# A change to a kernel

A Trainium2 kernel in raw Bass. Each change is traced through the code before it is run; then its result is given, and at the end why.

## The inputs

From the reference program:

~~~python
kernel_name = 'mk_flamingo_gated_d4_seqx_r8_f85d6c'
~~~

The reference program's inputs, by name, type and shape:

~~~text
x: float32 [128, 64, 128]
ctx_1024: float32 [128, 64, 128]
g_xattn: float32 [4]
g_ffn: float32 [4]
L0_xattn_gamma_x: float32 [128]
L0_xattn_beta_x: float32 [128]
L0_xattn_gamma_l: float32 [128]
L0_xattn_beta_l: float32 [128]
L0_xattn_Wq: float32 [128, 512]
L0_xattn_Wkv: float32 [128, 1024]
L0_xattn_Wo: float32 [512, 128]
L0_ffn_gate_w: float32 [8, 128]
L0_ffn_We: float32 [8, 128, 128]
L1_xattn_ln1_g: float32 [128]
L1_xattn_ln1_b: float32 [128]
L1_xattn_ln2_g: float32 [128]
L1_xattn_ln2_b: float32 [128]
L1_xattn_Wq: float32 [128, 128]
L1_xattn_Wk: float32 [128, 128]
L1_xattn_Wv: float32 [128, 128]
L1_xattn_Wfc: float32 [128, 128]
L1_ffn_W_fc: float32 [512, 128]
L1_ffn_W_proj: float32 [128, 512]
L2_xattn_Wk: float32 [128, 128]
L2_xattn_Wv: float32 [128, 128]
L2_xattn_bv: float32 [128]
L2_xattn_Wq: float32 [128, 128]
L2_xattn_bq: float32 [128]
L2_xattn_Wo: float32 [128, 128]
L2_xattn_bo: float32 [128]
L2_ffn_Wr: float32 [128, 8]
L2_ffn_br: float32 [8]
L2_ffn_W1: float32 [8, 128, 192]
L2_ffn_b1: float32 [8, 192]
L2_ffn_W2: float32 [8, 192, 128]
L2_ffn_b2: float32 [8, 128]
L3_xattn_WQ: float32 [128, 128]
L3_xattn_WK: float32 [128, 128]
L3_xattn_WV: float32 [128, 128]
L3_ffn_w_gate: float32 [384, 128]
L3_ffn_w_up: float32 [384, 128]
L3_ffn_w_down: float32 [128, 384]
~~~

## The kernel

This version passes the check below. Parts that the changes do not touch are left out, as marked.

~~~python
from contextlib import ExitStack
import concourse.bass as bass
from concourse import mybir
ALU = mybir.AluOpType
ACT = mybir.ActivationFunctionType
AX = mybir.AxisListType
F32 = mybir.dt.float32
I16 = mybir.dt.int16
U16 = mybir.dt.uint16
U32 = mybir.dt.uint32
P = 128
SEQ = 64
D = 128
PAIR = P // SEQ
EPS = 1e-5
EXPERTS = 8
GROUP = 4
GCOLS = GROUP * P
# ... lines 19 to 21 left out
HPAIRS = H0 // 2
VW = HD0 + 1
H1, HD1 = 16, 8
FF1 = 512
SPIKE_STEPS, BETA = 5, 0.9
HID2 = 192
CHUNKS2 = EXPERTS * HID2 // P
FF3 = 384
# ... lines 30 to 36 stand in the diff
    def __init__(self, idx, par):
        self.idx, self.par = idx, par
    def has(self, k):
        return not isinstance(self.idx, int) or self.idx >= k
    def back(self, k):
        return Tile(self.idx - k, (self.par - k) % 2)
class Signal:
    def __init__(self, sem, per=1, base=0):
        self.sem, self.per, self.base = sem, per, base
# ... lines 46 to 52 left out
    def at(self, t):
        return self.sems[t.par]
# ... lines 55 to 57 left out
        for sem in self.sems:
# ... lines 59 to 62 left out
class Kit:
    def __init__(self, nc, ctx, args, out):
        self.nc, self.ctx, self.a, self.out = nc, ctx, args, out
        self.T = args["x"].shape[0] // PAIR
        self.psum = ctx.enter_context(nc.psum_tensor("banks", [P, 8, 512], F32))
        self.x = self.sb("x_tiles", [P, self.T, D])
        self.konst = self.sb("konst", [P, C_END])
        self.arena = self.sb("arena", [P, 30720])
        self.taken, self.fronts, self.sems, self.counted = 0, {}, {}, {}
        self.ident = self.konst[:, C_IDENT:C_IDENT + P]
# ... lines 73 to 93 left out
        sem, base = self.shared_sem(name)
# ... lines 95 to 98 left out
    def transfers(self, n, name, per=1):
        (even, base), (odd, _) = (self.shared_sem(name + side) for side in ("_even", "_odd"))
# ... lines 101 to 105 left out
    def take(self, cols):
        a = self.arena[:, self.taken:self.taken + cols]
        self.taken += cols
        assert self.taken <= 30720, self.taken
        return a
# ... lines 111 to 121 left out
def tile_rstd(k, f, pool, t, slot, twice):
# ... lines 123 to 127 left out
    pool.tensor_tensor(k.rstd[:, slot, 0:1], k.ve[:, slot, 0:1], k.konst[:, C_MHALF:C_MHALF + 1],
                       ALU.pow).then_inc(f["rstd_ready"].sem, 1)
def tile_xhat(k, f, dve, t, slot, out=None):
    dve.wait_ge(*f["rstd_ready"](t))
    dve.tensor_scalar(k.xh[:, slot, :] if out is None else out, k.x[:, t.idx, :], k.mv[:, slot, 0, 0:1],
                      k.rstd[:, slot, 0:1], ALU.subtract, ALU.mult).then_inc(f["xhat_ready"].sem, 1)
# ... lines 134 to 139 left out
def prepare(k):
    nc, a, ps = k.nc, k.a, k.psum
# ... lines 142 to 150 left out
    k.w1a = sb("w1a", [P, 4, D])
# ... lines 152 to 173 left out
    turned, turned_sb, folded, folded_sb = (k.sem(n) for n in ("turned", "turned_sb", "folded", "folded_sb"))
    wkv = a["L0_xattn_Wkv"]
    loads = [
# ... lines 177 to 221 left out
    def all_loaded(eng):
        eng.wait_ge(loaded, 16 * len(loads))
    def scalar(act):
# ... lines 225 to 229 left out
        act.activation(k.spike_gate[:, :], k.gates[:, 5:6], ACT.Copy, scale=1.0 / SPIKE_STEPS).then_inc(gates_ready, 1)
        act.wait_ge(turned, 1)
        for dst, src in ((k.wfc1[:, :], ps[:, 0, :]), (k.wpr1[:, :, :].rearrange("p c d -> p (c d)"), ps[:, 1, :]),
                         (woT, ps[:, 2, 0:D]), (k.wg0[:, :], ps[:, 2, 2 * D:2 * D + EXPERTS]),
                         (k.b1c[:, :], ps[:, 2, 3 * D:3 * D + CHUNKS2])):
            act.activation(dst, src, ACT.Copy).then_inc(turned_sb, 1)
        act.wait_ge(gates_ready, 1)
        act.activation(k.B[1][:, :], ps[:, 2, D:2 * D], ACT.Copy, scale=k.gates[:, 3:4]).then_inc(turned_sb, 1)
        act.wait_ge(turned, 2)
        for i, w in enumerate((k.wup3, k.wgt3, k.wdn3)):
            act.activation(w[:, :, :].rearrange("p c d -> p (c d)"), ps[:, 3 + i, 0:3 * D], ACT.Copy).then_inc(turned_sb, 1)
        act.wait_ge(folded, 1)
        act.activation(k.A[0][:, :], ps[:, 6, 0:D], ACT.Copy).then_inc(folded_sb, 1)
        act.activation(k.A[1][:, :], ps[:, 6, D:2 * D], ACT.Copy).then_inc(folded_sb, 1)
        act.activation(k.bqk[:, :], ps[:, 6, 2 * D:2 * D + 1], ACT.Copy).then_inc(folded_sb, 1)
        act.wait_ge(folded, 2)
        act.activation(k.B[0][:, :], ps[:, 7, 0:D], ACT.Copy, scale=k.gates[:, 2:3]).then_inc(folded_sb, 1)
        act.activation(k.bout[:, :], ps[:, 7, D:2 * D], ACT.Copy, scale=k.gates[:, 2:3]).then_inc(folded_sb, 1)
    def vector(dve):
        all_loaded(dve)
        dve.tensor_scalar(bv_wide, k.konst[:, C_ONES:C_ONES + P], bcol[:, 0:1], None, ALU.mult).then_inc(built, 1)
        blocks = [P, 3, 12, BLOCK]
        dve.tensor_reduce(q_max, q_raw, AX.X, ALU.max, apply_absolute_value=True).then_inc(dequant, 1)
# ... lines 253 to 266 left out
    def tensor(pe):
# ... lines 268 to 275 left out
        pe.transpose(ps[:, 2, 3 * D:3 * D + CHUNKS2], b1_raw[0:CHUNKS2, :],
                     k.konst[0:CHUNKS2, C_IDENT:C_IDENT + CHUNKS2]).then_inc(turned, 1)
# ... lines 278 to 285 left out
        mm.then_inc(turned, 1)
# ... lines 287 to 301 left out
def attention0(k, no):
    nc, ps, T = k.nc, k.psum, k.T
# ... lines 304 to 306 left out
    two = lambda n: [k.take(n) for _ in range(2)]
# ... lines 308 to 314 left out
    V = [v.rearrange("p (b h e) -> p b h e", b=PAIR, e=VW) for v in two(PAIR * H0 * VW)]
    mx = k.take(2 * HPAIRS)
    prob = k.take(2 * 512).rearrange("p (o n) -> p o n", o=2)
    probT = k.take(2 * 512).rearrange("p (o c n) -> p o c n", o=2, c=HPAIRS)
# ... lines 319 to 326 left out
    preset = k.sem("L0_preset")
# ... lines 328 to 332 left out
        def body(at):
            if t := at(3):
                if t.has(2):
                    sp.wait_ge(*f["xT_psum"](t.back(2)))
                sp.dma_start(cin[t.par], ctx_dram[t.idx]).then_inc(ctx_loaded.at(t), 16)
            if t := at(1):
                sp.wait_ge(*s["z_ready"](t))
                sp.dma_start(k.z1T_dram[t.idx], z1o[t.par]).then_inc(k.z1T_stored.at(t), 16)
                sp.wait_ge(*s["ctxT_sb"](t))
                sp.dma_start(k.ctxT_dram[t.idx], cto[t.par]).then_inc(k.ctxT_stored.at(t), 16)
                sp.wait_ge(*s["kc"](t))
                if t.has(1):
                    sp.wait_ge(*s["ksin"](t.back(1)))
                for r in range(0, P, 32):
                    sp.dma_start(kr[r:r + 32, :], kc[r ^ 32:(r ^ 32) + 32, :]).then_inc(swapped.at(t), 16)
# ... lines 348 to 353 left out
        def body(at):
            if t := at(2):
                sl = t.par
                pool.wait_ge(*f["aggr"](t))
                k.hold(pool)
                pool.tensor_scalar(k.ve[:, sl, 0:1], k.mv[:, sl, 0, 1:2], 1.0 + EPS, EPS * EPS, ALU.mult, ALU.add)
                pool.tensor_scalar(k.ve[:, sl, 1:2], k.mv[:, sl, 1, 1:2], 1.0, EPS, ALU.mult, ALU.add)\
                    .then_inc(f["vareps"].sem, 1)
                pool.wait_ge(*f["vareps"](t))
                pool.tensor_tensor(k.rstd[:, sl, :], k.ve[:, sl, :],
                                   k.konst[:, C_MHALF:C_MHALF + 2], ALU.pow).then_inc(f["rstd_ready"].sem, 1)
# ... lines 365 to 378 left out
                mm.then_inc(s["s_psum"].sem, 1)
# ... lines 380 to 394 left out
                    mm.then_inc(s["k_psum"].sem, 1)
# ... lines 396 to 425 left out
                    mm.then_inc(s["pt_psum"].sem, 1)
# ... lines 427 to 474 left out
                    dve.tensor_reduce(m, sc, AX.X, ALU.max).then_inc(s["smax"].sem, 1)
# ... lines 476 to 478 left out
                        .then_inc(s["sshift"].sem, 1)
# ... lines 480 to 513 left out
    def scalar(act):
        k.ready(act)
        def body(at):
            def weights(o):
                if t := at(0):
                    act.wait_ge(*s["sshift"](t, o + 1))
                    act.activation(prob[:, o], prob[:, o], ACT.Exp, scale=HD0 ** -0.5).then_inc(s["prob"].sem, 1)
# ... lines 521 to 536 left out
                act.activation(QT.rearrange("p c b i -> p (c b i)"), ps[:, 3, :], ACT.Copy).then_inc(s["q_sb"].sem, 1)
# ... lines 538 to 546 left out
                        .then_inc(s["pt_sb"].sem, 1)
# ... lines 548 to 556 left out
class Route:
# ... lines 558 to 566 left out
    def run(self, dve, g):
        k, wide = self.k, [P, GROUP, EXPERTS]
# ... lines 569 to 581 left out
def group_front(k, f, xTg, bank, twice=False):
# ... lines 583 to 616 left out
    def act_part(act, g):
        act.wait_ge(*f["xT_psum"](g))
        act.activation(xTg[g.par], k.psum[:, bank, :], ACT.Copy).then_inc(f["xT_sb"].sem, 1)
# ... lines 620 to 624 left out
class Combine:
# ... lines 626 to 631 left out
    def scalar(self, act, g, j, coef, bank):
# ... lines 633 to 636 left out
        for i, e in enumerate(self.experts[1]):
            act.activation(self.scaled[t.par][:, i * D:(i + 1) * D], self.k.psum[:, bank, i * D:(i + 1) * D],
                           ACT.Copy, scale=coef[:, j, e:e + 1]).then_inc(s["scaled"].sem, 1)
# ... lines 640 to 673 left out
def experts0(k, no):
    ps, G = k.psum, k.T // GROUP
# ... lines 676 to 691 left out
    XT, LOGITS, COEFT, OUT = 0, 1, 2, 3
# ... lines 693 to 696 left out
    d_front, p_front, t_front, _ = group_front(k, f, None, XT)
    wide = [P, GROUP, EXPERTS]
# ... lines 699 to 702 left out
        def body(at):
            if g := at(2):
                sp.wait_ge(*s["ct_sb"](g))
                sp.dma_start(coef_dram[g.idx], coefT[g.par][0:COLS, :]).then_inc(coef_stored.at(g), 16)
                sp.wait_ge(*coef_stored(g))
                if g.has(2):
                    sp.wait_ge(*s["scaled"](g.back(2)))
                sp.dma_start(spread[g.par].rearrange("p e j n -> p j e n"),
                             coef_dram[g.idx].rearrange("(j e) n -> j e n", j=GROUP).partition_broadcast(P))\
                    .then_inc(coef_spread.at(g), 16)
        unrolled(G, 2, 0, body)
    def gpsimd(pool):
        def body(at):
            if g := at(4):
                if g.has(1):
                    pool.wait_ge(*f["xhat_ready"](sub(g.back(1), GROUP - 1)))
                p_front(pool, g)
        unrolled(G, 4, 0, body)
    def tensor(pe):
# ... lines 722 to 731 left out
        def body(at):
# ... lines 733 to 742 left out
            if g := at(2):
# ... lines 744 to 746 left out
                pe.transpose(ps[0:COLS, COEFT, 0:P], coef[g.par], k.ident).then_inc(s["ct_psum"].sem, 1)
# ... lines 748 to 750 left out
            if g := at(4):
# ... lines 752 to 754 left out
                for j in range(GROUP):
                    mm = pe.transpose(ps[:, XT, j * P:(j + 1) * P], k.xh[:, j, :], k.ident)
                mm.then_inc(f["xT_psum"].sem, 1)
        unrolled(G, 4, 0, body)
    def vector(dve):
        def top_two(g):
# ... lines 761 to 768 left out
            dve.tensor_tensor(gap, route.best[:, :, 1], route.best[:, :, 0], ALU.subtract).then_inc(s["gap"].sem, 1)
        def coefficients(g):
            dve.wait_ge(*s["share"](g))
            dve.wait_ge(*route.done(g))
            dve.tensor_tensor(part, hit, share.unsqueeze(3).broadcast_to([P, 2, GROUP, EXPERTS]), ALU.mult)\
# ... lines 774 to 788 left out
        def body(at):
            old, nxt, far, new = at(-1), at(1), at(3), at(4)
            if new:
                for j in range(GROUP):
                    d_front.stats(dve, new, j)
                d_front.aggr(dve, new)
            if old:
                dve.wait_ge(*s["out_psum"](old))
                dve.scalar_tensor_tensor(out=rows_of(old), in0=ps[:, OUT + old.par, :], scalar=k.gates[:, 4:5],
                                         in1=rows_of(old), op0=ALU.mult, op1=ALU.add)\
                    .then_inc(f["x_updated"].sem, GROUP)
            if far:
                top_two(far)
            if new:
                dve.wait_ge(*f["rstd_ready"](sub(new, GROUP - 1)))
                if new.has(1):
                    dve.wait_ge(*f["xhat_ready"](sub(new.back(1), GROUP - 1)))
                dve.scalar_tensor_tensor(out=shift, in0=k.mv[:, :, 0, 0], scalar=-1.0, in1=k.rstd[:, :, 0],
                                         op0=ALU.mult, op1=ALU.mult).then_inc(s["shift"].sem, 1)
            if nxt:
                weigh(nxt, 0, 3)
            if far:
                coefficients(far)
            if nxt:
                weigh(nxt, 3, EXPERTS)
        unrolled(G, 4, 1, body)
    def scalar(act):
        def body(at):
            if g := at(3):
                act.wait_ge(*s["gap"](g))
                if g.has(1):
                    act.wait_ge(*s["part"](g.back(1)))
                for n in range(2):
                    act.activation(share[:, n], gap, ACT.Sigmoid, scale=2.0 * n - 1.0).then_inc(s["share"].sem, 1)
            if g := at(2):
                act.wait_ge(*s["ct_psum"](g))
                if g.has(2):
                    act.wait_ge(*coef_stored(g.back(2)))
                act.activation(coefT[g.par][0:COLS, :], ps[0:COLS, COEFT, 0:P], ACT.Copy).then_inc(s["ct_sb"].sem, 1)
            if g := at(4):
                act.wait_ge(*s["shift"](g))
                if g.has(1):
                    act.wait_ge(*f["xT_psum"](g.back(1)))
                for j in range(GROUP):
                    act.activation(k.xh[:, j, :], k.x[:, g.idx * GROUP + j, :], ACT.Identity, scale=k.rstd[:, j, 0:1],
                                   bias=shift[:, j:j + 1]).then_inc(f["xhat_ready"].sem, 1)
                act.wait_ge(*f["xT_psum"](g))
                if g.has(LIVE):
                    act.wait_ge(*s["scaled"](g.back(LIVE)))
                act.activation(xT[g.idx % LIVE], ps[:, XT, :], ACT.Copy).then_inc(f["xT_sb"].sem, 1)
        unrolled(G, 4, 0, body)
    return dict(sync=sync, gpsimd=gpsimd, tensor=tensor, vector=vector, scalar=scalar)
def attention1(k, no):
    ps, T = k.psum, k.T
    f = k.front(no)
# ... lines 844 to 856 stand in the diff
    rec = k.take(H1)
# ... lines 858 to 866 stand in the diff
                if t.has(2):
                    sp.wait_ge(*s["vq_psum"](t.back(2)))
                for u in range(2):
                    sp.dma_start(zs[t.par][:, :, u, :], k.z1T_dram[t.idx].rearrange("p (b i) -> p b i", b=PAIR))\
# ... lines 871 to 908 stand in the diff
                    pe.wait_ge(*s["zt"](at(1)))
                for n in range(2):
                    pe.wait_ge(*s["pt_sb"](t, n + 1))
                    for c in range(4):
                        for b in range(PAIR):
# ... lines 914 to 946 stand in the diff
                    pe.wait_ge(*f["x_updated"](t.back(1)))
                pe.transpose(ps[:, 0, 0:D], on, k.ident).then_inc(s["ot_psum"].sem, 1)
            if t := at(2):
                pe.wait_ge(*f["xhat_ready"](t))
                if t.has(3):
                    pe.wait_ge(*s["onorm"](t.back(3)))
# ... lines 953 to 967 stand in the diff
            if t := at(3):
                dve.bn_stats(k.st[:, t.par, 0, :], k.x[:, t.idx, :]).then_inc(f["stats"].sem, 1)
            if t := at(0):
                shift(t, 0)
                maxima(t, 1)
            if t := at(3):
                dve.wait_ge(*f["stats"](t))
                k.hold(dve)
# ... lines 976 to 978 left out
            heads = ps[:, 7, 0:H1 * NV].rearrange("p (n e) -> p n e", e=NV)
            if t := at(-1):
                dve.wait_ge(*s["av"](t))
                dve.reciprocal(rec, heads[:, :, HD1]).then_inc(s["recip"].sem, 1)
            if t := at(-2):
                dve.wait_ge(*s["out_psum"](t))
                dve.scalar_tensor_tensor(out=k.x[:, t.idx, :], in0=ps[:, 0, D:2 * D], scalar=k.gates[:, 1:2],
                                         in1=k.x[:, t.idx, :], op0=ALU.mult, op1=ALU.add)\
                    .then_inc(f["x_updated"].sem, 1)
            if t := at(-1):
                dve.wait_ge(*s["recip"](t))
# ... lines 990 to 1027 stand in the diff
            if t := at(2):
                act.wait_ge(*f["xT_psum"](t))
                act.activation(zt[t.par], ps[:, 7, 3 * D:4 * D], ACT.Identity, scale=k.aff[:, 6:7],
                               bias=k.aff[:, 7:8]).then_inc(s["zt"].sem, 1)
        steps(act, T, 2, 1, body)
    return dict(sync=sync, gpsimd=gpsimd, tensor=tensor, vector=vector, scalar=scalar)
def spike_thresholds():
    import numpy as np
    def count(bits):
        y = np.array([bits], np.int32).view(np.float32)
        mem, fired = np.zeros_like(y), 0
        for _ in range(SPIKE_STEPS):
            mem = np.float32(BETA) * mem + y - (mem > 1).astype(np.float32)
            fired += int(mem[0] > 1)
        return fired
    at = lambda v: int(np.array([v], np.float32).view(np.int32)[0])
    edges = []
    for n in range(SPIKE_STEPS):
# ... lines 1046 to 1049 left out
        edges.append(float(np.array([low], np.int32).view(np.float32)[0]))
    return edges
def spiking1(k, no):
    ps, G = k.psum, k.T // GROUP
# ... lines 1054 to 1056 left out
    xTg = [k.take(GCOLS) for _ in range(2)]
    relu = k.take(NC * GCOLS).rearrange("p (c n) -> p c n", c=NC)
    sq = [v.rearrange("p (c n) -> p c n", c=NC) for v in (k.take(NC * GCOLS) for _ in range(2))]
    count = [k.take(GCOLS) for _ in range(2)]
# ... lines 1061 to 1065 left out
        def body(at):
            if g := at(3):
                p_front(pool, g)
        steps(pool, G, 3, 0, body)
    def tensor(pe):
        def body(at):
            if g := at(2):
                t_front(pe, g)
            if g := at(1):
                pe.wait_ge(*f["xT_sb"](g))
                for c in range(NC):
                    if g.has(1):
                        pe.wait_ge(*s["relu"](g.back(1), c + 1))
                    pe.matmul(ps[:, 1 + c, :], k.wfc1[:, c * P:(c + 1) * P], xTg[g.par], start=True, stop=True)\
                        .then_inc(s["h_psum"].sem, 1)
            if g := at(0):
                if g.has(2):
                    pe.wait_ge(*s["count"](g.back(2)))
                for j in range(GROUP):
                    for c in range(NC):
                        if j == 0:
                            pe.wait_ge(*s["sq"](g, c + 1))
                        mm = pe.matmul(ps[:, Y + g.par, j * P:(j + 1) * P], sq[g.par][:, c, j * P:(j + 1) * P],
                                       k.wpr1[:, c, :], start=c == 0, stop=c == NC - 1)
                mm.then_inc(s["y_psum"].sem, 1)
# ... lines 1091 to 1108 left out
        def body(at):
            g, new = at(-1), at(3)
            for n in range(GROUP):
                if new:
                    d_front.stats(dve, new, n)
                if g:
                    fired(g, n)
            if new:
                d_front.aggr(dve, new)
            if g:
                fired(g, SPIKE_STEPS - 1)
            if new:
                for j in range(GROUP):
                    d_front.xhat(dve, new, j)
            if g:
                update(g)
        steps(dve, G, 3, 1, body)
    def scalar(act):
        def body(at):
            if g := at(2):
                a_front(act, g)
            if g := at(1):
                for c in range(NC):
                    act.wait_ge(*s["h_psum"](g, c + 1))
                    if g.has(1):
                        act.wait_ge(*s["sq"](g.back(1), c + 1))
                    act.activation(relu[:, c, :], ps[:, 1 + c, :], ACT.Relu).then_inc(s["relu"].sem, 1)
                for c in range(NC):
                    act.wait_ge(*s["relu"](g, c + 1))
                    if c == 0 and g.has(2):
                        act.wait_ge(*s["y_psum"](g.back(2)))
                    act.activation(sq[g.par][:, c, :], relu[:, c, :], ACT.Square).then_inc(s["sq"].sem, 1)
# ... lines 1141 to 1145 left out
def context_attention(layer):
    biased, masked = layer == 2, layer == 3
    SCALE = D ** -0.5
    LEAD = 5
    def stage(k, no):
        ps, G = k.psum, k.T // GROUP
        f = k.front(no)
        f.update(k.sigs(G, dict(xT_psum=1, xT_sb=1)))
        k.stage_memory()
        two = lambda n: [k.take(n) for _ in range(2)]
        by_tile = lambda v: v.rearrange("p (j n) -> p j n", j=GROUP)
        xh, xT, qT, pT = two(GCOLS), two(GCOLS), two(GCOLS), two(GCOLS)
        cT = two(GCOLS)
        VS = D + 1
        vb = [by_tile(k.take(GROUP * VS)) for _ in range(3)]
        prob = [by_tile(v) for v in two(GCOLS)]
        sm, shifted = by_tile(k.take(GROUP * SEQ)), [by_tile(v) for v in two(GROUP * SEQ)]
        xb = two(GCOLS)
        mx, rec = two(GROUP), k.take(GROUP)
        A, B = k.A[layer - 2], k.B[layer - 2]
        XT, Q, S, V, PT, OUT = 0, 1, 2, 3, 4, 5
        HALF = GROUP // 2
# ... lines 1168 to 1171 left out
        preset = k.sem(f"A{layer}_preset")
        cT_loaded = k.transfers(G, "cT_loaded")
        ctxT_dram = k.ctxT_dram.rearrange("(n j) p i -> n p j i", j=GROUP)
        d_front, p_front, _, _ = group_front(k, f, None, XT)
        def sync(sp):
            def body(at):
                if g := at(4):
                    if g.has(2):
                        sp.wait_ge(*s["s_psum"](g.back(2)))
                        sp.wait_ge(*s["v_psum"](g.back(2)))
                    sp.dma_start(by_tile(cT[g.par]), ctxT_dram[g.idx]).then_inc(cT_loaded.at(g), 16)
            unrolled(G, 4, 0, body)
        def gpsimd(pool):
            for n in range(2):
                pool.memset(prob[n], 0.0).then_inc(preset, 1)
            for n in range(3):
                pool.memset(vb[n][:, :, D:VS], 1.0).then_inc(preset, 1)
            def body(at):
                if g := at(LEAD):
                    p_front(pool, g)
                if biased and (g := at(0)):
                    if g.has(2):
                        pool.wait_ge(*f["x_updated"](sub(g.back(2), GROUP - 1)))
                        k.hold(pool)
                    pool.tensor_tensor(by_tile(xb[g.par]), k.x[:, g.idx * GROUP:(g.idx + 1) * GROUP, :],
                                       k.bout[:, :].unsqueeze(1).broadcast_to([P, GROUP, D]), ALU.add)\
                        .then_inc(s["biased"].sem, 1)
            unrolled(G, LEAD, 0, body)
        def tensor(pe):
            pe.wait_ge(preset, 5)
            def body(at):
                if g := at(2):
                    pe.wait_ge(*s["q_sb"](g))
                    pe.wait_ge(*cT_loaded(g))
                    if g.has(1):
                        pe.wait_ge(*s["masked" if masked else "sshift"](g.back(1)))
# ... lines 1208 to 1212 left out
                    mm.then_inc(s["s_psum"].sem, 1)
                if g := at(3):
                    pe.wait_ge(*f["xT_sb"](g))
                    if g.has(1):
                        pe.wait_ge(*s["q_sb"](g.back(1)))
# ... lines 1218 to 1232 left out
                if g := at(1):
                    pe.wait_ge(*s["prob"](g))
                    if g.has(1):
                        pe.wait_ge(*s["pt_sb"](g.back(1)))
                    for j in range(GROUP):
                        mm = pe.transpose(ps[:, PT, j * P:(j + 1) * P], prob[g.par][:, j], k.ident)
                    mm.then_inc(s["pt_psum"].sem, 1)
                if g := at(0):
                    pe.wait_ge(*s["pt_sb"](g))
                    pe.wait_ge(*s["v_sb"](g))
                    for j in range(GROUP):
                        if g.has(1) and j % HALF == 0:
                            pe.wait_ge(*f["x_updated"](sub(g.back(1), j + HALF - 1)))
# ... lines 1246 to 1250 left out
        def vector(dve):
            def update(g):
                for h in range(2):
                    dve.wait_ge(*s["out_psum"](g, h + 1))
                    sums = ps[:, OUT + h, 0:HALF * VS].rearrange("p (j n) -> p j n", n=VS)[:, :, D]
                    dve.reciprocal(rec[:, h * HALF:(h + 1) * HALF], sums).then_inc(s["recip"].sem, 1)
                if biased:
                    dve.wait_ge(*s["biased"](g))
                for j in range(GROUP):
                    if j % HALF == 0:
                        dve.wait_ge(*s["recip"](g, j // HALF + 1))
# ... lines 1262 to 1267 left out
            def softmax(g):
                dve.wait_ge(*s["s_psum"](g))
                src = by_tile(ps[:, S, 0:GROUP * SEQ])
                if masked:
                    dve.tensor_tensor(sm, src, k.konst[:, C_CAUSAL:C_CAUSAL + SEQ].unsqueeze(1)
                                      .broadcast_to([P, GROUP, SEQ]), ALU.mult).then_inc(s["masked"].sem, 1)
                    dve.wait_ge(*s["masked"](g))
                    src = sm
                dve.tensor_reduce(mx[g.par], src, AX.X, ALU.max).then_inc(s["smax"].sem, 1)
                dve.wait_ge(*s["smax"](g))
                if g.has(2):
                    dve.wait_ge(*s["prob"](g.back(2)))
                dve.tensor_tensor(shifted[g.par], src, mx[g.par].unsqueeze(2).broadcast_to([P, GROUP, SEQ]),
                                  ALU.subtract).then_inc(s["sshift"].sem, 1)
            def body(at):
                new, now, old = at(LEAD), at(2), at(-1)
                if new:
                    for j in range(GROUP):
                        d_front.stats(dve, new, j)
                    d_front.aggr(dve, new)
                if old:
                    update(old)
                if now:
                    softmax(now)
                if new:
                    if new.has(2):
                        dve.wait_ge(*f["xT_psum"](new.back(2)))
                    for j in range(GROUP):
                        tile_xhat(k, f, dve, sub(new, j), j, out=xh[new.par][:, j * D:(j + 1) * D])
            unrolled(G, LEAD, 1, body)
        def scalar(act):
            act.wait_ge(preset, 5)
            def body(at):
# ... lines 1301 to 1306 left out
                            .then_inc(s["q_sb"].sem, 1)
                    else:
                        act.activation(qT[g.par], ps[:, Q, :], ACT.Copy).then_inc(s["q_sb"].sem, 1)
# ... lines 1310 to 1319 left out
                if g := at(2):
# ... lines 1321 to 1323 left out
                    for b in range(PAIR):
                        rows = slice(64 * b, 64 * b + 64)
                        act.activation(prob[g.par][rows, :, b * SEQ:(b + 1) * SEQ], shifted[g.par][rows], ACT.Exp,
                                       scale=SCALE).then_inc(s["prob"].sem, 1)
# ... lines 1328 to 1331 left out
                    act.activation(pT[g.par], ps[:, PT, :], ACT.Copy).then_inc(s["pt_sb"].sem, 1)
# ... lines 1333 to 1335 left out
def experts2(k, no):
    ps, G = k.psum, k.T // GROUP
# ... lines 1338 to 1345 left out
    smax, ssum, srec = k.take(GROUP), k.take(GROUP), k.take(GROUP)
    coefT = k.take(GCOLS)
    HALF = P // 2
    SCALED = 2 * EXPERTS
    XT, LOGITS, COEFT, HID, NHID, OUT = 0, 1, 2, 3, 3, 6
# ... lines 1351 to 1356 left out
    wide = [P, GROUP, EXPERTS]
# ... lines 1358 to 1360 left out
        def body(at):
            if g := at(2):
                sp.wait_ge(*s["ct_sb"](g))
                sp.dma_start(coef_dram[g.idx], coefT[0:EXPERTS, :]).then_inc(coef_stored.at(g), 16)
                sp.wait_ge(*coef_stored(g))
                if g.has(2):
                    sp.wait_ge(*s["scaled"](g.back(2)))
                sp.dma_start(wide_coef[g.par].rearrange("p e n -> p (e n)"),
                             coef_dram[g.idx].rearrange("e n -> (e n)").partition_broadcast(P))\
                    .then_inc(coef_spread.at(g), 16)
        steps(sp, G, 2, 0, body)
    def gpsimd(pool):
        def body(at):
            if g := at(3):
                p_front(pool, g)
# ... lines 1376 to 1427 left out
    def vector(dve):
        def scores(g):
            dve.wait_ge(*s["l_psum"](g))
            dve.tensor_tensor(score, ps[:, LOGITS, 0:GROUP * EXPERTS].rearrange("p (j e) -> p j e", j=GROUP),
                              k.br2[:, :].unsqueeze(1).broadcast_to(wide), ALU.add).then_inc(s["score"].sem, 1)
            dve.wait_ge(*s["score"](g))
            dve.tensor_reduce(smax, score, AX.X, ALU.max).then_inc(s["smax"].sem, 1)
            dve.wait_ge(*s["smax"](g))
            dve.tensor_tensor(shifted, score, smax.unsqueeze(2).broadcast_to(wide), ALU.subtract)\
                .then_inc(s["shifted"].sem, 1)
# ... lines 1438 to 1501 left out
        def body(at):
            nxt, far = at(1), at(2)
            for q in range(GROUP):
                if nxt:
                    hidden_out(nxt, 3 * q)
                if far and q == 0:
                    act.wait_ge(*s["shifted"](far))
                    act.activation(expd, shifted, ACT.Exp).then_inc(s["expd"].sem, 1)
                if far and q == 2:
                    act.wait_ge(*s["ct_psum"](far))
                    if far.has(1):
                        act.wait_ge(*coef_stored(far.back(1)))
                        act.wait_ge(*s["b2_psum"](far.back(1)))
                    act.activation(coefT[0:EXPERTS, :], ps[0:EXPERTS, COEFT, :], ACT.Copy).then_inc(s["ct_sb"].sem, 1)
            if at(3):
                a_front(act, at(3))
        steps(act, G, 3, 0, body)
    return dict(sync=sync, gpsimd=gpsimd, tensor=tensor, vector=vector, scalar=scalar)
def quantised3(k, no):
    ps, T, G = k.psum, k.T, k.T // GROUP
# ... lines 1522 to 1542 left out
    local, wide = sb("local_max", [P, 2]), sb("wide_max", [2, P])
    top = sb("top_max", [2, 1])
    scale = {n: sb(f"scale_{n}", [P, w]) for n, w in dict(x=1, ug=2, gs=1, o=1).items()}
# ... lines 1546 to 1555 left out
    d_front, p_front, _, _ = group_front(k, f, None, 0)
# ... lines 1557 to 1647 left out
    def vector(dve):
# ... lines 1649 to 1671 left out
        def first(at):
            if g := at(0):
                for n in range(2 * CHUNKS3):
                    dve.wait_ge(*s["p_psum"](g, n + 1))
                    k.hold(dve)
                    dve.tensor_reduce(ugmax[:, n // CHUNKS3, g.idx, n % CHUNKS3:n % CHUNKS3 + 1], ps[:, 1 + n, :],
                                      AX.X, ALU.max, apply_absolute_value=True).then_inc(s["pmax"].sem, 1)
            if g := at(2):
# ... lines 1680 to 1685 left out
                dve.tensor_scalar(xd[:, :], xq[:, :], scale["x"][:, :], None, ALU.mult).then_inc(s["xd"].sem, 1)
# ... lines 1687 to 1705 left out
        dve.tensor_scalar(sprod[:, :], scale["gs"][:, :], scale["ug"][:, 0:1], 1.0 / QSIG, ALU.mult, ALU.mult)\
# ... lines 1707 to 1711 left out
        def third(at):
# ... lines 1713 to 1717 left out
            if g := at(0):
                dve.wait_ge(*s["prod"](g))
                k.hold(dve)
                dve.tensor_reduce(omax[:, bass.ds(g.idx, 1)], prod[g.par], AX.X, ALU.max, apply_absolute_value=True)\
# ... lines 1722 to 1725 left out
        dve.tensor_scalar(down[:, :], scale["o"][:, :], k.gates[:, 7:8], None, ALU.mult).then_inc(final, 1)
# ... lines 1727 to 1738 left out
    def scalar(act):
        def normalise(at):
            if g := at(1):
                act.wait_ge(*s["shift"](g))
                for j in range(GROUP):
                    act.activation(xhs[:, g.idx, j * P:(j + 1) * P], k.x[:, sub(g, j).idx, :], ACT.Identity,
                                   scale=affine[:, g.par, 0, j:j + 1],
# ... lines 1746 to 1748 left out
        def first(at):
            if g := at(1):
                act.wait_ge(*s["t_psum"](g))
                k.hold(act)
                act.activation(xdT[:, g.idx, :], ps[:, 0, :], ACT.Copy).then_inc(s["xdT"].sem, 1)
        steps(act, G, 1, 0, first)
        scale_known(act, "ug")
        def second(at):
            if g := at(0):
                for c in range(CHUNKS3):
                    act.wait_ge(*s["c_psum"](g, c + 1))
                    k.hold(act)
                    act.activation(upq[:, g.idx, c * GCOLS:(c + 1) * GCOLS], ps[:, 1 + c, :], ACT.Copy,
                                   scale=inv["ug"][:, 0:1]).then_inc(s["upq"].sem, 1)
                if g.has(2):
                    act.wait_ge(*s["gs"](g.back(2)))
                for c in range(CHUNKS3):
                    act.wait_ge(*s["c_psum"](g, CHUNKS3 + c + 1))
                    act.activation(gq[g.par][:, c * GCOLS:(c + 1) * GCOLS], ps[:, 1 + CHUNKS3 + c, :], ACT.Copy,
                                   scale=inv["ug"][:, 1:2]).then_inc(s["gq"].sem, 1)
                act.wait_ge(*s["gq"](g))
                act.activation(sig[g.par], gq[g.par], ACT.Sigmoid, scale=scale["ug"][:, 1:2]).then_inc(s["sig"].sem, 1)
# ... lines 1771 to 1774 left out
        def third(at):
            if g := at(0):
                act.wait_ge(*gs_loaded(g))
                k.hold(act)
                act.activation(gq2[:, g.idx, :], gin[g.par], ACT.Copy, scale=inv["gs"][:, :])\
# ... lines 1780 to 1782 left out
        def last(at):
            if g := at(0):
# ... lines 1785 to 1787 left out
                act.activation(of[g.par], oq, ACT.Copy).then_inc(s["of"].sem, 1)
            if g := at(1):
# ... lines 1790 to 1792 left out
                act.activation(oq, oprod, ACT.Copy, scale=inv["o"][:, :]).then_inc(s["oq"].sem, 1)
# ... lines 1794 to 1796 left out
def flamingo(nc, args, out, last=8):
    with ExitStack() as ctx:
# ... lines 1799 to 1803 left out
        ov = out.rearrange("(t b) s d -> (b s) t d", b=PAIR)
# ... lines 1805 to 1813 left out
        def _(sp):
# ... lines 1815 to 1824 left out
        def _(pool):
            run(pool, "gpsimd")
        @block.tensor
        def _(pe):
            run(pe, "tensor")
        @block.vector
        def _(dve):
            run(dve, "vector")
        @block.scalar
        def _(act):
            run(act, "scalar")
def shape_constants():
    import numpy as np
    c = np.zeros((P, C_END), np.float32)
    c[:, C_IDENT:C_IDENT + P] = np.eye(P)
    freq = (np.float32(1.0) / np.float32(10000.0) ** (np.arange(0, HD0, 2, dtype=np.float32) / np.float32(HD0)))
    theta = np.arange(SEQ, dtype=np.float32)[:, None] * freq.astype(np.float32)[None, :]
    angles = np.concatenate([theta, theta] * 2, axis=1).T
    c[:, C_COS:C_COS + SEQ], c[:, C_SIN:C_SIN + SEQ] = np.cos(angles), np.sin(angles)
# ... lines 1844 to 1850 stand in the diff
    return c
def kernel(**inputs):
    import numpy as np
    import concourse.bacc as bacc
    from concourse.bass_utils import run_bass_kernel_spmd
    nc = bacc.Bacc("TRN2", target_bir_lowering=False, num_devices=1)
    arrays, args = {}, {}
    for name, a in list(inputs.items()) + [("shape_constants", shape_constants())]:
        a = np.ascontiguousarray(a)
# ... lines 1860 to 1865 left out
~~~

## The check

Each version is built for the chip and then run in the instruction-level simulator with its race detector on. The run must end, and the outputs must be finite and agree with the reference within bounds. A version can fail by a data race, a semaphore race, a deadlock, NaN or inf, wrong values, a read of memory that it has not written, or a refusal by the build. The simulator fills memory that was never written with NaN and refuses most reads of bytes that still belong to an earlier tile.

## Change 1, to the kernel above

~~~diff
--- before.py
+++ after.py
@@ -30,7 +30,7 @@
 CHUNKS3 = FF3 // P
 BLOCK = 32
 QMAX_A, QMAX_W, QSIG = 32767.0, 7.0, 65536.0
-C_IDENT, C_COS, C_SIN, C_IOTA, C_MASK8, C_CAUSAL, C_MHALF, C_ONES = \
+C_IDENT, C_COS, C_SIN, C_IOTA, C_MASK4, C_CAUSAL, C_MHALF, C_ONES = \
     0, 128, 192, 256, 264, 272, 336, 340
 C_END = C_ONES + 128
 class Tile:
@@ -844,13 +844,15 @@
     f["xT_psum"] = k.sig(T, "xT_psum")
     k.stage_memory()
     two = lambda n: [k.take(n) for _ in range(2)]
-    HALF = H1 // 2
+    HALF, ROWS = H1 // 2, 32
+    QUARTER = ROWS // HD1
     zt = two(P)
     zs = [z.rearrange("p (b u i) -> p b u i", b=PAIR, u=2) for z in two(4 * SEQ)]
-    QB = [q.rearrange("p (n b i) -> p n b i", n=2, b=PAIR) for q in two(4 * SEQ)]
-    KM = [v.rearrange("p (n h i) -> p n h i", n=2, h=HALF) for v in two(2 * HALF * SEQ)]
+    qT, kT = two(P), two(P)
+    KM = [v.rearrange("p (b h i) -> p b h i", b=PAIR, h=QUARTER) for v in two(PAIR * QUARTER * SEQ)]
     NV = HD1 + 1
-    VB = [v.rearrange("p (b n h e) -> p b n h e", b=PAIR, h=2, e=NV) for v in two(PAIR * H1 * NV)]
+    VB = [v.rearrange("p (b n h e) -> p b n h e", b=PAIR, h=2, e=NV)
+          for v in (k.take(PAIR * H1 * NV) for _ in range(3))]
     mx = k.take(H1).rearrange("p (n h) -> p n h", n=2)
     prob = [v.rearrange("p (n h i) -> p n h i", n=2, h=HALF) for v in two(H1 * SEQ)]
     probT = k.take(H1 * SEQ).rearrange("p (n i) -> p n i", n=2)
@@ -858,9 +860,10 @@
     on, oT = k.take(D), k.take(D)
     loads = [k.transfers(T, f"z_loaded{u}") for u in range(2)]
     s = k.sigs(T, dict(
-        zt=1, k_psum=1, vq_psum=1, qb=2, km=1, vb=2, s_psum=2, smax=2, sshift=2, prob=2, pt_psum=2, pt_sb=2,
+        zt=1, k_psum=1, vq_psum=1, k_sb=1, q_sb=1, km=1, vb=2, s_psum=1, smax=2, sshift=2, prob=2, pt_psum=2, pt_sb=2,
         av=1, recip=1, onorm=1, ot_psum=1, ot_sb=1, out_psum=1))
     preset = k.sem("A1_preset")
+    PT, S = 2, 3
     def sync(sp):
         def body(at):
             if t := at(3):
@@ -871,38 +874,61 @@
                         .then_inc(loads[u].at(t), 16)
         steps(sp, T, 3, 0, body)
     def gpsimd(pool):
-        for n in range(2):
+        for n in range(3):
             pool.memset(VB[n], 0.0).then_inc(preset, 1)
-            pool.memset(QB[n], 0.0).then_inc(preset, 1)
-        pool.wait_ge(preset, 4)
-        for n in range(2):
+        pool.wait_ge(preset, 3)
+        for n in range(3):
             for h in range(2):
                 pool.memset(VB[n][64 * h:64 * h + 64, :, :, h, HD1:NV], 1.0).then_inc(preset, 1)
-        pool.wait_ge(preset, 8)
+        pool.wait_ge(preset, 9)
         def body(at):
             if t := at(3):
                 tile_rstd(k, f, pool, t, t.par, True)
         steps(pool, T, 3, 0, body)
     def tensor(pe):
+        def weights_turned(t, n):
+            pe.wait_ge(*s["prob"](t, n + 1))
+            for c in range(4):
+                mm = pe.transpose(ps[:, PT, c * P:(c + 1) * P],
+                                  prob[t.par][:, n, 2 * c:2 * c + 2].rearrange("p h i -> p (h i)"), k.ident)
+            mm.then_inc(s["pt_psum"].sem, 1)
         def body(at):
             if t := at(0):
-                pe.wait_ge(*s["qb"](t))
+                pe.wait_ge(*s["q_sb"](t))
                 pe.wait_ge(*s["km"](t))
-                for n in range(2):
-                    pe.matmul(ps[:, 3 + n, :], QB[t.par][:, n].rearrange("p b i -> p (b i)"),
-                              KM[t.par][:, n].rearrange("p h i -> p (h i)"), start=True, stop=True)\
-                        .then_inc(s["s_psum"].sem, 1)
+                if t.has(1):
+                    pe.wait_ge(*s["sshift"](t.back(1)))
+                for b in range(PAIR):
+                    for r in range(4):
+                        rows = slice(ROWS * r, ROWS * r + ROWS)
+                        mm = pe.matmul(ps[64 * b:64 * b + 64, S + r, 0:QUARTER * SEQ],
+                                       qT[t.par][rows, b * SEQ:(b + 1) * SEQ],
+                                       KM[t.par][rows, b].rearrange("p h i -> p (h i)"), start=True, stop=True)
+                mm.then_inc(s["s_psum"].sem, 1)
+            if t := at(-1):
+                pe.wait_ge(*s["pt_sb"](t, 1))
+                weights_turned(t, 1)
             if t := at(-2):
                 pe.wait_ge(*s["ot_sb"](t))
                 pe.matmul(ps[:, 0, D:2 * D], oT, k.w1a[:, 3, :], start=True, stop=True).then_inc(s["out_psum"].sem, 1)
             if t := at(1):
                 for u in range(2):
                     pe.wait_ge(*loads[u](t))
+                pe.wait_ge(*s["k_sb"](t))
                 if t.has(1):
                     pe.wait_ge(*s["vb"](t.back(1)))
                 for b in range(PAIR):
                     pe.matmul(ps[:, 1, (b + 1) * D:(b + 2) * D], zs[t.par][:, b].rearrange("p u i -> p (u i)"),
                               k.w1a[:, 2, :], start=True, stop=True)
+            if t := at(2):
+                for u in range(2):
+                    pe.wait_ge(*loads[u](t))
+                pe.matmul(ps[:, 1, 3 * D:4 * D], k.w1a[:, 1, :], zs[t.par][:, :, 0, :], start=True, stop=True)\
+                    .then_inc(s["k_psum"].sem, 1)
+            if t := at(1):
+                pe.wait_ge(*s["zt"](t))
+                pe.matmul(ps[:, 1, 0:D], k.w1a[:, 0, :], zt[t.par], start=True, stop=True)\
+                    .then_inc(s["vq_psum"].sem, 1)
             if t := at(-1):
                 pe.wait_ge(*s["vb"](t))
                 if at(1):
@@ -914,33 +940,12 @@
                             m = 4 * n + c
                             mm = pe.matmul(ps[64 * b:64 * b + 64, 7, m * 2 * NV:(m + 1) * 2 * NV],
                                            probT[:, n, c * P + b * SEQ:c * P + (b + 1) * SEQ],
-                                           VB[t.par][:, b, m].rearrange("p h e -> p (h e)"), start=True, stop=True)
+                                           VB[t.idx % 3][:, b, m].rearrange("p h e -> p (h e)"), start=True, stop=True)
                 mm.then_inc(s["av"].sem, 1)
-            if t := at(2):
-                for u in range(2):
-                    pe.wait_ge(*loads[u](t))
+            if t := at(0):
                 if t.has(1):
-                    pe.wait_ge(*s["km"](t.back(1)))
-                for n in range(2):
-                    for b in range(PAIR):
-                        mm = pe.matmul(ps[64 * b:64 * b + 64, 2, n * SEQ:(n + 1) * SEQ],
-                                       k.w1a[:, 1, 64 * n:64 * n + 64], zs[t.par][:, b, 0, :], start=True, stop=True)
-                mm.then_inc(s["k_psum"].sem, 1)
-            if t := at(1):
-                pe.wait_ge(*s["zt"](t))
-                for n in range(2):
-                    for b in range(PAIR):
-                        mm = pe.matmul(ps[64 * b:64 * b + 64, 1, n * SEQ:(n + 1) * SEQ],
-                                       k.w1a[:, 0, 64 * n:64 * n + 64], zt[t.par][:, b * SEQ:(b + 1) * SEQ],
-                                       start=True, stop=True)
-                mm.then_inc(s["vq_psum"].sem, 1)
-            if t := at(0):
-                for n in range(2):
-                    pe.wait_ge(*s["prob"](t, n + 1))
-                    for c in range(4):
-                        mm = pe.transpose(ps[:, 5 + n, c * P:(c + 1) * P],
-                                          prob[t.par][:, n, 2 * c:2 * c + 2].rearrange("p h i -> p (h i)"), k.ident)
-                    mm.then_inc(s["pt_psum"].sem, 1)
+                    pe.wait_ge(*s["pt_sb"](t.back(1)))
+                weights_turned(t, 0)
             if t := at(-1):
                 pe.wait_ge(*s["onorm"](t))
                 if t.has(1):
@@ -953,15 +958,17 @@
                 pe.transpose(ps[:, 7, 3 * D:4 * D], k.xh[:, t.par, :], k.ident).then_inc(f["xT_psum"].sem, 1)
         steps(pe, T, 2, 2, body)
     def vector(dve):
+        def scores(n):
+            return ps[:, S + 2 * n:S + 2 * n + 2, 0:QUARTER * SEQ].rearrange("p r (h i) -> p r h i", h=QUARTER)
         def maxima(t, n):
-            dve.wait_ge(*s["s_psum"](t, n + 1))
-            dve.tensor_reduce(mx[:, n], ps[:, 3 + n, :].rearrange("p (h i) -> p h i", i=SEQ), AX.X, ALU.max)\
+            dve.wait_ge(*s["s_psum"](t))
+            dve.tensor_reduce(mx[:, n].rearrange("p (r h) -> p r h", r=2), scores(n), AX.X, ALU.max)\
                 .then_inc(s["smax"].sem, 1)
         def shift(t, n):
             dve.wait_ge(*s["smax"](t, n + 1))
-            dve.tensor_tensor(prob[t.par][:, n], ps[:, 3 + n, :].rearrange("p (h i) -> p h i", i=SEQ),
-                              mx[:, n].unsqueeze(2).broadcast_to([P, HALF, SEQ]), ALU.subtract)\
-                .then_inc(s["sshift"].sem, 1)
+            dve.tensor_tensor(prob[t.par][:, n].rearrange("p (r h) i -> p r h i", r=2), scores(n),
+                              mx[:, n].rearrange("p (r h) -> p r h", r=2).unsqueeze(3)
+                              .broadcast_to([P, 2, QUARTER, SEQ]), ALU.subtract).then_inc(s["sshift"].sem, 1)
         def body(at):
             if t := at(0):
                 maxima(t, 0)
@@ -990,38 +997,44 @@
                 dve.tensor_tensor(on.rearrange("p (n e) -> p n e", e=HD1), heads[:, :, 0:HD1],
                                   rec.unsqueeze(2).broadcast_to([P, H1, HD1]), ALU.mult).then_inc(s["onorm"].sem, 1)
             if t := at(2):
-                dve.wait_ge(*s["k_psum"](t))
-                dve.tensor_tensor(KM[t.par], ps[:, 2, 0:P].rearrange("p (n i) -> p n i", n=2).unsqueeze(2)
-                                  .broadcast_to([P, 2, HALF, SEQ]),
-                                  k.konst[:, C_MASK8:C_MASK8 + HALF].unsqueeze(1).unsqueeze(3)
-                                  .broadcast_to([P, 2, HALF, SEQ]), ALU.mult).then_inc(s["km"].sem, 1)
+                wide = [P, PAIR, QUARTER, SEQ]
+                dve.wait_ge(*s["k_sb"](t))
+                dve.tensor_tensor(KM[t.par], kT[t.par].rearrange("p (b i) -> p b i", b=PAIR).unsqueeze(2).broadcast_to(wide),
+                                  k.konst[:, C_MASK4:C_MASK4 + QUARTER].unsqueeze(1).unsqueeze(3).broadcast_to(wide),
+                                  ALU.mult).then_inc(s["km"].sem, 1)
             if t := at(3):
                 tile_xhat(k, f, dve, t, t.par)
         steps(dve, T, 3, 2, body)
     def scalar(act):
-        act.wait_ge(preset, 8)
-        def body(at):
+        act.wait_ge(preset, 9)
+        def weights(t, n):
+            act.wait_ge(*s["sshift"](t, n + 1))
+            act.activation(prob[t.par][:, n], prob[t.par][:, n], ACT.Exp, scale=HD1 ** -0.5)\
+                .then_inc(s["prob"].sem, 1)
+        def turned(t, n):
+            act.wait_ge(*s["pt_psum"](t, n + 1))
+            act.activation(probT[:, n], ps[:, PT, :], ACT.Copy).then_inc(s["pt_sb"].sem, 1)
+        def body(at):
+            if t := at(-1):
+                turned(t, 1)
             if t := at(0):
-                for n in range(2):
-                    act.wait_ge(*s["sshift"](t, n + 1))
-                    act.activation(prob[t.par][:, n], prob[t.par][:, n], ACT.Exp, scale=HD1 ** -0.5)\
-                        .then_inc(s["prob"].sem, 1)
+                weights(t, 0)
+            if at(1):
+                act.wait_ge(*s["vq_psum"](at(1)))
+            if t := at(2):
+                act.wait_ge(*s["k_psum"](t))
+                act.activation(kT[t.par], ps[:, 1, 3 * D:4 * D], ACT.Copy).then_inc(s["k_sb"].sem, 1)
             if t := at(1):
-                act.wait_ge(*s["vq_psum"](t))
-                for b in range(PAIR):
-                    rows = slice(64 * b, 64 * b + 64)
-                    act.activation(QB[t.par][rows, :, b, :], ps[rows, 1, 0:P].rearrange("p (n i) -> p n i", n=2),
-                                   ACT.Copy).then_inc(s["qb"].sem, 1)
+                act.activation(qT[t.par], ps[:, 1, 0:D], ACT.Copy).then_inc(s["q_sb"].sem, 1)
                 for h in range(2):
                     rows = slice(64 * h, 64 * h + 64)
-                    act.activation(VB[t.par][rows, :, :, h, 0:HD1],
+                    act.activation(VB[t.idx % 3][rows, :, :, h, 0:HD1],
                                    ps[rows, 1, D:3 * D].rearrange("p (b n h e) -> p b n h e", b=PAIR, h=2,
                                                                   e=HD1)[:, :, :, h],
                                    ACT.Copy).then_inc(s["vb"].sem, 1)
             if t := at(0):
-                for n in range(2):
-                    act.wait_ge(*s["pt_psum"](t, n + 1))
-                    act.activation(probT[:, n], ps[:, 5 + n, :], ACT.Copy).then_inc(s["pt_sb"].sem, 1)
+                weights(t, 1)
+                turned(t, 0)
             if t := at(-1):
                 act.wait_ge(*s["ot_psum"](t))
                 act.activation(oT, ps[:, 0, 0:D], ACT.Copy).then_inc(s["ot_sb"].sem, 1)
@@ -1844,7 +1857,7 @@
     c[:, C_SIN:C_SIN + SEQ] *= np.where(np.arange(P) % HD0 < HD0 // 2, -1, 1)[:, None]
     c[:, C_IOTA:C_IOTA + EXPERTS] = np.arange(EXPERTS)
     rows = np.arange(P)
-    c[:, C_MASK8:C_MASK8 + 8] = (rows[:, None] // HD1) % 8 == np.arange(8)
+    c[:, C_MASK4:C_MASK4 + 8] = (rows[:, None] // HD1) % 4 == np.arange(8)
     c[:, C_CAUSAL:C_CAUSAL + SEQ] = np.arange(SEQ) <= rows[:, None] % SEQ
     c[:, C_MHALF:C_MHALF + 4] = -0.5
     c[:, C_ONES:C_ONES + P] = 1.0
~~~

### Trace

1. Hunks, in order.
 - `C_MASK8` becomes `C_MASK4`, at column 264.
 - Buffers: `QB` goes and `qT`, `kT` (two each) come. `KM` becomes [P, 2, 4, 64]. `VB` gets three buffers.
 - Signals: `k_sb`, `q_sb` and `s_psum` count 1 per tile; `qb` goes. `PT, S = 2, 3`.
 - gpsimd: three zero memsets, six ones memsets, waits 3 and 9.
 - tensor: scores in 32-row pieces to banks 3 to 6. K goes to bank 1 columns 384:512, Q to bank 1 columns 0:128. Transposes go to bank 2, with the n=1 half moved to the next trip.
 - vector: `scores(n)` views, and `km` from `kT`. scalar: reordered evacuations, with `VB[t.idx % 3]`.
 - The mask constant becomes `% 4`.

2. Numerics. Row p holds head p // 8. Rows 32r to 32r+31 hold heads 4r to 4r+3, and the mask `(rows // HD1) % 4 == h` picks head 4r+h. Bank 3+r therefore holds 4 × 64 = 256 columns of heads 4r to 4r+3. `scores(1)` takes banks 5 and 6, heads 8 to 15, which is the order `prob[:, 1]` had. Mask columns 4 to 7 are zero and unread. The old `qb`/`C_MASK8` names have no printed readers left.

3. Do row tiles collide in PSUM? Row tiles start at 0, 32, 64, 96 and column tiles at 0 and 64, all legal positions by the Trainium skill's TensorE page. Each r has its own bank `S + r`, so two row tiles never write one bank. The single increment stands on the last matmul. That page says matmuls complete in program order, so `s_psum` at t+1 covers all eight.

4. Bank 1. In trip i PE writes V(i+1), K(i+2), Q(i+1). ACT reads K only after `act.wait_ge(*s["vq_psum"](at(1)))` and `k_psum`, so all three writes are over. On trip -2 there is no at(1), and K(0) is the only write. The next V waits for `k_sb(t)` and for `vb(t.back(1))`, which ACT raises after its Q read. No overlap remains.

5. Bank 2. Transposes of (i, 0) wait for `pt_sb(t.back(1))`, both halves. Transposes of (i, 1), in trip i+1, wait for `pt_sb(t, 1)`. The counts run 2i+1, 2i+2 on both engines, because the n=1 half of tile i precedes the n=0 half of i+1. `probT[:, 0]` is rewritten only after `pt_psum(i, 1)`, issued after av(i-1). `probT[:, 1]` follows `pt_psum(i, 2)`, in trip i+1, after av(i-1) in trip i. Closed.

6. Banks 3 to 6 and `prob`. Scores(i) wait for `sshift(t.back(1))`, both halves. Shift(i) rewrites `prob` of tile i-2 only after `s_psum(i)`, issued after the trip i-1 transposes that read it. Closed.

7. SBUF reuse. `qT(i+1)` is written after `vq_psum(i+1)`, behind scores(i) and hence scores(i-1). `kT(i+2)` is written after `k_psum(i+2)`, behind scores(i), which waited for `km(i)`. `KM(i+2)` follows `k_sb(i+2)`, behind the same scores(i). With three slots, `VB(i+1)` replaces tile i-2, whose av ran in PE trip i-1, before `vq_psum(i+1)`. The presets count 3 then 3 + 6 = 9, and ACT waits for 9. All ordered.

8. Deadlock? Trip 0: scores(0) need `q_sb(0)` from ACT trip -1 and `km(0)` from DVE trip -2. ACT waits `sshift(0,1)`, then `vq_psum(1)`, whose `k_sb(1)`, `vb(0)`, `zt(1)` come from ACT trip -1. Middle trip 5: ACT `turned(4,1)` needs `prob(4,2)` and `pt_sb(4,1)`, both from ACT trip 4. PE's out(3) needs `ot_sb(3)` from ACT trip 4. DVE's `km(7)` needs `k_sb(7)`, raised before ACT's `weights(5,1)`. Last: ACT's lag of 1 gives trip T for `turned(T-1,1)`, and PE's lag of 2 gives out(T-1). No cycle appears. The lines of `shift(t, 1)` are left out, but either position beside the av wait works.

9. Operands. The K matmul's moving operand `zs[t.par][:, :, 0, :]` is [P, 2, 64] against an output of 128 columns: equal counts, unmergeable strides, legal as an access pattern; the Trainium skill does not say whether the builder wants equal ranks. Space shrinks: `qT`+`kT` replace `QB` at 512 columns, `KM` loses 1024, `VB` gains 288.

10. Can `VB[t.idx % 3]` be evaluated? `VB` is a Python list, so the index must be a Python int. `Tile` carries `par` beside `idx`, and `has` reads `not isinstance(self.idx, int) or self.idx >= k`: some driver hands out an `idx` that is not an int, and `par` is what still selects buffers then. Two drivers exist, `steps` and `unrolled`. The printed code that indexes a list by index modulo a non-2 count, `xT[g.idx % LIVE]`, stands under `unrolled(G, 4, 0, body)`. Under `steps`, printed buffers are chosen by `par`, and quantised3 writes `bass.ds(g.idx, 1)`, a runtime-style slice.

11. attention1 still ends with `steps(pe, T, 2, 2, body)` and `steps(act, T, 2, 1, body)`; no hunk changes that. In the looped middle trips `t.idx` would be a register expression, and `% 3` of it is not a Python int, so the list lookup raises while the kernel is being built. A loop that repeats two trips also could not pick among three slots by position. The body of `steps` is left out, so a full unroll at this T is not excluded; the non-int test in `has` speaks against it.

12. Weighing. Banks, semaphores, buffers and head order close. The fault met first is `VB[t.idx % 3]` in a stage driven by `steps`: it would stop the build before any simulation, in both the PE and ACT bodies. The remaining doubt is the unseen body of `steps`. If that unrolls fully, the riskiest access is K in bank 1, closed by ACT's wait on `vq_psum(at(1))` and PE's wait on `k_sb`. The forecast is a refusal at build.

Verdict before the run: the build refuses it (chance of passing: 39 in 100).

### Result

The version passed the check. It also gave the right result on a Trainium2 chip.

## Why change 1 passed

A near version failed with a data race:

~~~text
RaceCondition: Single-core race (core 0)
WRITE(arena) without proper synchronization with prior op READ(arena) which is PE instruction #4884, but this WRITE is only synchronized with PE instructions through #4883.
Prior Instruction I-9301 :  PE Matmult wait:S[pt_sb]>=129 out=[dt.float32@banks_set+3584:[[4096, 64], [1, 18]]] in=[dt.float32@arena_set+2304:[[30720, 128], [1, 18]], dt.float32@arena_set+4944:[[30720, 128], [1, 64]]] start_tensor_calc=True stop_tensor_calc=True tile_size=(128, 64) tile_position=(0, 0) 
[cut]
~~~

From that version to this one:

~~~diff
--- before.py
+++ after.py
@@ -852,5 +852,6 @@
     KM = [v.rearrange("p (b h i) -> p b h i", b=PAIR, h=QUARTER) for v in two(PAIR * QUARTER * SEQ)]
     NV = HD1 + 1
-    VB = [v.rearrange("p (b n h e) -> p b n h e", b=PAIR, h=2, e=NV) for v in two(PAIR * H1 * NV)]
+    VB = [v.rearrange("p (b n h e) -> p b n h e", b=PAIR, h=2, e=NV)
+          for v in (k.take(PAIR * H1 * NV) for _ in range(3))]
     mx = k.take(H1).rearrange("p (n h) -> p n h", n=2)
     prob = [v.rearrange("p (n h i) -> p n h i", n=2, h=HALF) for v in two(H1 * SEQ)]
@@ -874,11 +875,11 @@
         steps(sp, T, 3, 0, body)
     def gpsimd(pool):
-        for n in range(2):
+        for n in range(3):
             pool.memset(VB[n], 0.0).then_inc(preset, 1)
-        pool.wait_ge(preset, 2)
-        for n in range(2):
+        pool.wait_ge(preset, 3)
+        for n in range(3):
             for h in range(2):
                 pool.memset(VB[n][64 * h:64 * h + 64, :, :, h, HD1:NV], 1.0).then_inc(preset, 1)
-        pool.wait_ge(preset, 6)
+        pool.wait_ge(preset, 9)
         def body(at):
             if t := at(3):
@@ -940,5 +941,5 @@
                             mm = pe.matmul(ps[64 * b:64 * b + 64, 7, m * 2 * NV:(m + 1) * 2 * NV],
                                            probT[:, n, c * P + b * SEQ:c * P + (b + 1) * SEQ],
-                                           VB[t.par][:, b, m].rearrange("p h e -> p (h e)"), start=True, stop=True)
+                                           VB[t.idx % 3][:, b, m].rearrange("p h e -> p (h e)"), start=True, stop=True)
                 mm.then_inc(s["av"].sem, 1)
             if t := at(0):
@@ -1006,5 +1007,5 @@
         steps(dve, T, 3, 2, body)
     def scalar(act):
-        act.wait_ge(preset, 6)
+        act.wait_ge(preset, 9)
         def weights(t, n):
             act.wait_ge(*s["sshift"](t, n + 1))
@@ -1028,5 +1029,5 @@
                 for h in range(2):
                     rows = slice(64 * h, 64 * h + 64)
-                    act.activation(VB[t.par][rows, :, :, h, 0:HD1],
+                    act.activation(VB[t.idx % 3][rows, :, :, h, 0:HD1],
                                    ps[rows, 1, D:3 * D].rearrange("p (b n h e) -> p b n h e", b=PAIR, h=2,
                                                                   e=HD1)[:, :, :, h],
~~~

The tightest place is slot reuse in `VB`. In trip i, PE issues the Q matmul for tile i+1, which raises `vq_psum`, and only then the value matmuls of tile i-1. ACT writes tile i+1's V after `act.wait_ge(*s["vq_psum"](at(1)))`, so it may run while tile i-1 is still being read. With `t.par`, tiles i-1 and i+1 share a slot. With `VB[t.idx % 3]`, tile i+1 replaces tile i-2, whose value matmuls PE issued a trip earlier. The Trainium skill's TensorE page says matmuls complete in program order, so `vq_psum` covers them.

The near version's message fits. Its operands at `arena_set+2304` and `+4944` are `VB[0]` and `probT` by the `take` sums (256 + 512 + 512 + 1024; then 576 + 16 + 2048), and the output at 3584 is bank 7. The write is ordered only through #4883, likely the Q matmul, with the value matmul next as #4884. The cut part would name the writer; likely ACT's V copy.

The two wait values changed with the third buffer: 3 zero memsets plus 6 ones memsets make 9. The deciding rule, a wait on an earlier matmul does not order a later one, comes from the code and the message.

The trace in hindsight. Steps 10 and 11 went wrong: "In the looped middle trips `t.idx` would be a register expression, and `% 3` of it is not a Python int". That was assumed from `not isinstance(self.idx, int)`. The same line also has `self.idx >= k` for integers, so `has` allows both kinds and shows nothing about which one attention1 receives. `xT[g.idx % LIVE]` under `unrolled` and `bass.ds(g.idx, 1)` in quantised3 were analogies from other stages, not evidence about this one. The built version shows that the lookup resolves under `steps(pe, T, 2, 2, body)`.

Step 7 had already closed the real risk: "`VB(i+1)` replaces tile i-2, whose av ran in PE trip i-1, before `vq_psum(i+1)`". Asking there what two slots would do gives the collision with tile i-1, and explains why the diff gives `VB` a third buffer. Step 12 ranked the unproved build refusal above that finding. The counts in steps 4 to 9 recheck.

To carry over. When a change moves a reader later on the PE queue than the matmul whose semaphore releases the buffer's next writer, count the slots between the tile being written and the oldest tile still unread at that point.
